# A change to a kernel

A Trainium2 kernel in raw Bass. Each change is traced through the code before it is run; then its result is given, and at the end why.

## The kernel

This version passes the check below. Parts that the changes do not touch are left out, as marked.

~~~python
from contextlib import ExitStack
import concourse.bass as bass
from concourse import mybir
ALU = mybir.AluOpType
ACT = mybir.ActivationFunctionType
AX = mybir.AxisListType
F32 = mybir.dt.float32
I32 = mybir.dt.int32
P = 128
NODES, D = 1250, 512
KC = D // P
NODE_ROWS = 125
NODE_TILES = NODES // NODE_ROWS
EDGES, EF = 20000, 128
EDGE_ROWS = 125
PADS = P - EDGE_ROWS
EDGE_TILES = EDGES // EDGE_ROWS
SUPER = 4
SUPERS = EDGE_TILES // SUPER
PLACES = EDGE_TILES * P
SPAN = PLACES // P
HEADS = 16
HEAD = D // HEADS
HALF = EDGE_TILES // 2
# ... lines 25 to 34 left out
assert NODE_TILES * NODE_ROWS == NODES and EDGE_TILES * EDGE_ROWS == EDGES and SUPERS * SUPER == EDGE_TILES
assert SUM_ROWS >= NODES + P
class Chain:
    def __init__(self, eng, sem, base=0):
        self.eng, self.sem, self.base, self.n = eng, sem, base, 0
    def __call__(self, instruction):
        self.n += 1
        instruction.then_inc(self.sem, 1)
        self.eng.wait_ge(self.sem, self.base + self.n)
class Memory:
    def __init__(self, nc, ctx, prefix):
        self.nc, self.ctx, self.prefix = nc, ctx, prefix
    def sb(self, name, shape, dtype=F32):
        return self.ctx.enter_context(self.nc.sbuf_tensor(f"{self.prefix}_{name}", shape, dtype))
    def ps(self, name, shape=(P, D)):
        return self.ctx.enter_context(self.nc.psum_tensor(f"{self.prefix}_{name}", list(shape), F32))
    def sem(self, name):
        return self.ctx.enter_context(self.nc.semaphore(f"{self.prefix}_{name}"))
def row_bc(vector):
    return vector.partition_broadcast(P)
def col(vector):
    return vector.rearrange("(c p) -> p c", p=P)
def reciprocal_root(dve, link, var, root, out, tmp):
    link(dve.reciprocal(out, root))
    link(dve.tensor_tensor(tmp, out, out, ALU.mult))
    link(dve.tensor_tensor(tmp, tmp, var, ALU.mult))
    link(dve.tensor_scalar(tmp, tmp, -0.5, 1.5, ALU.mult, ALU.add))
    link(dve.tensor_tensor(out, out, tmp, ALU.mult))
RECIPROCAL_ROOT_LINKS = 5
def wait_here(eng, passed):
    eng.sem_inc(passed, 1)
def prepare_weights(nc, w, keep, dram):
    with ExitStack() as ctx:
        m = Memory(nc, ctx, "prep")
        cT_h = m.sb("cT_h", [P, 2, KC, D])
        cT_e = m.sb("cT_e", [P, 2, KC, EF])
        mean = m.sb("mean", [P, 3, 5])
        b_mean = m.sb("b_mean", [P, 3])
        b_col = m.sb("b_col", [P, 2, KC])
        rows_i = m.sb("rows_i", [HALF, 2, 2, EDGE_ROWS], I32)
        rows = m.sb("rows", [HALF, 2, 2, P])
        pad_i = m.sb("pad_i", [HALF, 2, P], I32)
        zero = m.sb("zero", [P, SUM_W])
# ... lines 78 to 84 stand in the diff
        pT = [m.ps(f"pT{i}") for i in range(2)]
        pE = [m.ps(f"pE{i}") for i in range(2)]
        pQ = m.ps("pQ")
        pG = m.ps("pG")
        pI = m.ps("pI")
        loaded = [m.sem(f"loaded_{x}") for x in "kvq"]
        small = m.sem("small_loaded")
        idx_loaded = m.sem("idx_loaded")
        consts = m.sem("consts")
        pool_own = m.sem("pool_own")
        dve_own = m.sem("dve_own")
        centred = m.sem("centred")
        turned = m.sem("turned")
# ... lines 98 to 108 left out
        GROUPS = EDGE_TILES // 16
        block = ctx.enter_context(nc.Block())
        @block.sync
        def _(sp):
            for n, (x, tiles) in enumerate(nets):
                sp.dma_start(keep.w1[x][:, :, :], w[f"h{x}_W1"].rearrange("(r p) n -> p r n", p=P)).then_inc(loaded[n], 16)
            sp.dma_start(keep.x[:, :, :], w["x"].rearrange("(t p) n -> p t n", p=NODE_ROWS)).then_inc(keep.x_loaded, 16)
            sp.wait_ge(rows_ready, 2)
            for half in range(2):
                sp.dma_start(dram.dst_rows[half * HALF:(half + 1) * HALF, :], rows[:, half, 1, :]).then_inc(stored, 16)
            sp.wait_ge(stored, 32)
            for g in range(GROUPS):
                if g >= 2:
                    sp.wait_ge(drow_used, g - 1)
                src = dram.dst_rows[16 * g:16 * g + 16, :].rearrange("t p -> (t p)").partition_broadcast(P)
                sp.dma_start(drow[:, g % 2, :, :].rearrange("p t e -> p (t e)"), src).then_inc(drow_in[g % 2], 16)
            sp.wait_ge(zeroed, SUM_TABLES * 16)
        @block.scalar
        def _(act):
            for half in range(2):
                for i, name in enumerate(("src", "dst")):
                    act.dma_start(rows_i[:, half, i, :],
                                  w[name].rearrange("(h t p) -> h t p", h=2, p=EDGE_ROWS)[half]).then_inc(idx_loaded, 16)
            for x, _ in nets:
                act.dma_start(keep.b1[x][:, :], row_bc(w[f"h{x}_b1"])).then_inc(small, 16)
                act.dma_start(keep.be[x][:, :], col(w[f"h{x}_be"]), allow_slow_non_contiguous=True).then_inc(small, 16)
            for n, (x, _) in enumerate(nets[:2]):
# ... lines 136 to 140 left out
            act.wait_ge(consts, 1)
            for t in range(SUM_TABLES):
                act.dma_start(dram.sums[t].rearrange("(p r) f -> p r f", r=SUM_ROWS // P),
                              zero[:, :].unsqueeze(1).to_broadcast([P, SUM_ROWS // P, SUM_W])).then_inc(zeroed, 16)
            for n in range(2):
                for c in range(KC):
                    k = n * KC + c
                    act.wait_ge(turned, k + 1)
                    act.activation(cT_h[:, n, c, :], pT[k % 2][:, :], ACT.Copy).then_inc(turned_sb, 1)
                    act.activation(cT_e[:, n, c, :], pE[k % 2][:, 0:EF], ACT.Copy).then_inc(turned_sb, 1)
                act.wait_ge(products, n + 1)
                act.activation(keep.w_p[:, n, :, :], pQ[:, :].rearrange("p (r n) -> p r n", r=KC), ACT.Copy, scale=2.0)\
                   .then_inc(products_sb, 1)
                act.activation(keep.gram[:, n, :], pG[:, 0:EF], ACT.Copy).then_inc(products_sb, 1)
                act.activation(keep.b_p[:, n, :], pG[:, EF:2 * EF], ACT.Copy, scale=2.0).then_inc(products_sb, 1)
        @block.gpsimd
        def _(pool):
            pool.memset(zero[:, :], 0.0).then_inc(consts, 1)
            pool.memset(keep.ident[:, :], 0.0).then_inc(pool_own, 1)
            pool.memset(earlier[:, :], 1.0).then_inc(pool_own, 1)
            pool.wait_ge(pool_own, 2)
            pool.affine_select(out=keep.ident[:, :], in_=keep.ident[:, :], compare_op=ALU.not_equal, fill=1.0,
                               base=0, pattern=[[-1, P]], channel_multiplier=1).then_inc(consts, 1)
            pool.affine_select(out=earlier[:, :], in_=earlier[:, :], compare_op=ALU.is_gt, fill=0.0,
                               base=0, pattern=[[-1, P]], channel_multiplier=1).then_inc(consts, 1)
# ... lines 166 to 179 stand in the diff
            for i in range(2):
                dve.tensor_copy(rows[:, :, i, 0:EDGE_ROWS], rows_i[:, :, i, :]).then_inc(rows_ready, 1)
            dve.wait_ge(small, 13 * 16)
            for n, (x, tiles) in enumerate(nets):
                dve.wait_ge(loaded[n], 16)
                w1 = keep.w1[x]
                link(dve.tensor_reduce(mean[:, n, 0:tiles], w1[:, :, :], AX.X, ALU.add))
                link(dve.tensor_scalar(mean[:, n, 0:tiles], mean[:, n, 0:tiles], -1.0 / D, None, ALU.mult))
                for r in range(tiles):
                    link(dve.tensor_scalar(w1[:, r, :], w1[:, r, :], mean[:, n, r:r + 1], None, ALU.add))
                link(dve.tensor_reduce(b_mean[:, n:n + 1], keep.b1[x][:, :], AX.X, ALU.add))
                link(dve.tensor_scalar(b_mean[:, n:n + 1], b_mean[:, n:n + 1], -1.0 / D, None, ALU.mult))
                link(dve.tensor_scalar(keep.b1[x][:, :], keep.b1[x][:, :], b_mean[:, n:n + 1], None, ALU.add))
                if n < 2:
                    link(dve.tensor_scalar(b_col[:, n, :], b_col[:, n, :], b_mean[:, n:n + 1], None, ALU.add))
                    dve.tensor_tensor(keep.w1e[x][:, :], w1[:, 4, :], keep.g[x][:, :], ALU.mult).then_inc(centred, 1)
# ... lines 196 to 198 left out
            link(dve.tensor_copy(keep.dst_f[:, :].rearrange("p (h t) -> p h t", h=2), turned_rows[:, 1, :, :]))
            link(dve.tensor_scalar(flag[:, :], keep.dst_f[:, :], float(NODES), None, ALU.is_lt))
            link(dve.tensor_tensor(fill[:, :], flag[:, :], keep.dst_f[:, :], ALU.mult))
            link(dve.tensor_copy(keep.dst_i[:, :], fill[:, :]))
            for g in range(GROUPS):
                dve.wait_ge(drow_in[g % 2], 16 * (g // 2 + 1))
                mine = keep.dst_f[:, 16 * g:16 * g + 16].unsqueeze(2).to_broadcast([P, 16, P])
                mm = dve.tensor_tensor(same[:, :, :], drow[:, g % 2, :, :], mine, ALU.is_equal)
                mm.then_inc(drow_used, 1)
# ... lines 208 to 224 stand in the diff
                    k = 2 * i + half
                    mm = pe.transpose(pI[:, k * HALF:(k + 1) * HALF], rows[:, half, i, :], keep.ident[0:HALF, 0:HALF])
            mm.then_inc(rows_turned, 1)
            for n in range(2):
                x = nets[n][0]
                pe.wait_ge(centred, n + 1)
                for c in range(KC):
# ... lines 232 to 234 left out
                    for r in range(KC):
                        pe.transpose(pT[k % 2][:, r * P:(r + 1) * P], keep.w1[x][:, r, c * P:(c + 1) * P], keep.ident[:, :])
                    pe.transpose(pE[k % 2][:, 0:EF], keep.w1[x][:, 4, c * P:(c + 1) * P], keep.ident[:, :]).then_inc(turned, 1)
# ... lines 238 to 246 left out
                for c in range(KC):
                    mm = pe.matmul(pG[:, EF:2 * EF], b_col[:, n, c:c + 1].to_broadcast([P, P]), cT_e[:, n, c, :],
                                   start=(c == 0), stop=(c == KC - 1))
                mm.then_inc(products, 1)
def node_tables(nc, w, keep, dram):
    with ExitStack() as ctx:
        m = Memory(nc, ctx, "node")
        R = NODE_ROWS
# ... lines 255 to 271 left out
        pH = m.ps("pH")
        pF = [m.ps(f"pF{i}") for i in range(3)]
        pP = m.ps("pP")
        pT = m.ps("pT")
        pQ = m.ps("pQ")
        w2_loaded = m.sem("w2_loaded")
        own = m.sem("dve_own")
# ... lines 279 to 296 left out
        block = ctx.enter_context(nc.Block())
        @block.sync
        def _(sp):
            sp.dma_start(w2q[:, :, :], w["hq_W2"].rearrange("(r p) n -> p r n", p=P)).then_inc(w2_loaded, 16)
            with sp.Fori(0, NODE_TILES) as i:
                rows = bass.ds(i * R, R)
                sp.wait_ge(rows_ready, i + 1)
                for n in range(2):
                    sp.dma_start(dram.table[n][rows, :], row[:, n, :]).then_inc(rows_stored, 16)
                sp.wait_ge(q_ready, i + 1)
                sp.dma_start(dram.query[rows, :], q_row[:, :]).then_inc(q_stored, 16)
            sp.wait_ge(rows_stored, NODE_TILES * 32)
            sp.wait_ge(q_stored, NODE_TILES * 16)
        @block.vector
        def _(dve):
            dve.memset(row[:, :, :], 0.0).then_inc(own, 1)
            dve.wait_ge(own, 1)
            dve.wait_ge(keep.x_loaded, 16)
            with dve.Fori(0, NODE_TILES) as i:
                link = Chain(dve, own, i * LINKS + 1)
# ... lines 317 to 324 left out
                dve.tensor_scalar(h[:, :], x, mv[:, 0:1], rstd[:, 0:1], ALU.subtract, ALU.mult).then_inc(h_ready, 1)
# ... lines 326 to 333 left out
                dve.tensor_scalar(q_norm[:, :], first[:, 2, :], rstd[:, 1:2], None, ALU.mult).then_inc(q_normed, 1)
# ... lines 335 to 337 left out
                for n, net in enumerate("kv"):
                    link(dve.tensor_tensor(row[:, n, 0:D], first[:, n, :], keep.g[net][0:R, :], ALU.mult))
                    link(dve.tensor_tensor(row[:, n, T_P:T_P + EF], pP[0:R, n * EF:(n + 1) * EF], keep.b_p[0:R, n, :], ALU.add))
                    link(dve.tensor_scalar(row[:, n, T_SQ:T_SQ + 1], sumsq[:, n:n + 1], EPS, None, ALU.add))
                dve.sem_inc(rows_ready, 1)
# ... lines 343 to 345 left out
                link(dve.tensor_tensor(q_bias[:, :], q_row[:, 0:D], keep.b2k[0:R, :], ALU.mult))
                link(dve.tensor_reduce(q_row[:, D:Q_W], q_bias[:, :].rearrange("p (h d) -> p h d", h=HEADS), AX.X, ALU.add))
                dve.sem_inc(q_ready, 1)
                assert link.n == LINKS
        @block.scalar
        def _(act):
            with act.Fori(0, NODE_TILES) as i:
                act.wait_ge(var_ready, 2 * i + 1)
                act.activation(root[:, 0:1], var[:, 0:1], ACT.Sqrt).then_inc(root_ready, 1)
                act.wait_ge(h_turned, i + 1)
                act.wait_ge(kept, 2 * i)
                act.activation(hT[:, :, :], pH[:, 0:KC * R].rearrange("p (c r) -> p c r", c=KC), ACT.Copy).then_inc(hT_ready, 1)
                for k, n in enumerate((2, 0, 1)):
                    act.wait_ge(first_sb, 3 * i + k + 1)
                    act.activation(square[:, n, :], first[:, n, :], ACT.Square, scale=D ** -0.5,
                                   accum_out=sumsq[:, n:n + 1]).then_inc(squared, 1)
                    if n == 2:
                        act.wait_ge(var_ready, 2 * i + 2)
                        act.activation(root[:, 1:2], var[:, 1:2], ACT.Sqrt).then_inc(root_ready, 1)
                act.wait_ge(q_turned, i + 1)
                for c in range(KC):
                    act.activation(qT[:, c, :], pT[:, c * R:(c + 1) * R], ACT.Relu, bias=keep.be["q"][:, c:c + 1],
                                   scale=keep.g_col_q[:, c:c + 1]).then_inc(qT_ready, 1)
        @block.gpsimd
        def _(pool):
            with pool.Fori(0, NODE_TILES) as i:
                pool.wait_ge(h_ready, i + 1)
                wait_here(pool, keep.pool_passed)
                pool.tensor_copy(keep.h[:, bass.ds(i, 1), :].rearrange("p a n -> p (a n)"), h[:, :]).then_inc(kept, 1)
                pool.wait_ge(hT_ready, i + 1)
                wait_here(pool, keep.pool_passed)
                pool.tensor_copy(keep.hT[:, :, bass.ds(i * R, R)], hT[:, :, :]).then_inc(kept, 1)
        @block.tensor
        def _(pe):
            pe.wait_ge(w2_loaded, 16)
            with pe.Fori(0, NODE_TILES) as i:
                pe.wait_ge(h_ready, i + 1)
                for c in range(KC):
                    mm = pe.transpose(pH[:, c * R:(c + 1) * R], h[:, c * P:(c + 1) * P], keep.ident[0:R, 0:R])
                mm.then_inc(h_turned, 1)
                pe.wait_ge(hT_ready, i + 1)
                pe.wait_ge(own, i * LINKS)
                for n, net in ((2, "q"), (0, "k"), (1, "v")):
                    for c in range(KC):
                        mm = pe.matmul(pF[n][0:R, :], hT[:, c, :], keep.w1[net][:, c, :], start=(c == 0), stop=(c == KC - 1))
                for n in range(2):
                    for c in range(KC):
                        mm = pe.matmul(pP[0:R, n * EF:(n + 1) * EF], hT[:, c, :], keep.w_p[:, n, c, :],
                                       start=(c == 0), stop=(c == KC - 1))
                mm.then_inc(first_done, 1)
                pe.wait_ge(q_normed, i + 1)
                for c in range(KC):
                    mm = pe.transpose(pT[:, c * R:(c + 1) * R], q_norm[:, c * P:(c + 1) * P], keep.ident[0:R, 0:R])
                mm.then_inc(q_turned, 1)
                pe.wait_ge(qT_ready, KC * (i + 1))
# ... lines 401 to 406 stand in the diff
    side_w = HEADS if values else Q_W
    with ExitStack() as ctx:
        m = Memory(nc, ctx, f"edge_{net}")
        w2 = m.sb("w2", [P, KC, D])
        ef = [m.sb(f"ef{s}", [P, SUPER, EF]) for s in range(2)]
        table = [m.sb(f"table{s}", [P, SUPER, TABLE_W]) for s in range(2)]
        side = [m.sb(f"side{s}", [P, SUPER, side_w]) for s in range(2)]
        src_at = [m.sb(f"src_at{s}", [P, SUPER], I32) for s in range(2)]
        side_at = [m.sb(f"side_at{s}", [P, SUPER], I32) for s in range(2)]
        out_at = [m.sb(f"out_at{s}", [P, SUPER], I32) for s in range(2)]
# ... lines 417 to 435 left out
        pT = m.ps("pT")
        pG = m.ps("pG")
        pH = [m.ps(f"pH{b}") for b in range(2)]
        pL = [m.ps(f"pL{b}") for b in range(2)]
        if values:
            pS = m.ps("pS")
            pD = m.ps("pD")
# ... lines 443 to 451 left out
        pool_own = m.sem("pool_own")
        own = m.sem("dve_own")
# ... lines 454 to 477 left out
        block = ctx.enter_context(nc.Block())
        @block.sync
        def _(sp):
            sp.dma_start(w2[:, :, :], w[f"h{net}_W2"].rearrange("(r p) n -> p r n", p=P)).then_inc(w2_loaded, 16)
            sp.wait_ge(cleared, 2)
            with sp.Fori(0, PAIRS) as i:
                for s in range(2):
                    j = 2 * i + s
                    sp.wait_ge(efT_n_turned, 2 * i)
                    sp.dma_start(ef[s][0:EDGE_ROWS, :, :],
                                 w["edge_attr_128"][bass.ds(j * (SUPER * EDGE_ROWS), SUPER * EDGE_ROWS), :]
                                 .rearrange("(t p) f -> p t f", t=SUPER)).then_inc(ef_in[s], 16)
                    if values:
                        sp.wait_ge(front_done, 2 * i)
                        sp.dma_start(drow[s][:, :, :].rearrange("p t e -> p (t e)"),
                                     dram.dst_rows[bass.ds(j * SUPER, SUPER), :].rearrange("t p -> (t p)").partition_broadcast(P))\
                          .then_inc(drow_in[s], 16)
            for t in range(SUPER):
                sp.wait_ge(out_done[t], 16 * SUPERS)
        @block.gpsimd
        def _(pool):
            for s in range(2):
                pool.memset(ef[s][:, :, :], 0.0).then_inc(cleared, 1)
            def gather(i, s):
                j = 2 * i + s
                cols = bass.ds(j * SUPER, SUPER)
                pool.tensor_copy(src_at[s][:, :], keep.src_i[:, cols]).then_inc(pool_own, 1)
                pool.tensor_copy(side_at[s][:, :], (keep.place_i if values else keep.dst_i)[:, cols]).then_inc(pool_own, 1)
                pool.tensor_copy(out_at[s][:, :], (keep.sum_i if values else keep.place_i)[:, cols]).then_inc(pool_own, 1)
                pool.wait_ge(pool_own, 3 * j + 3)
# ... lines 508 to 539 left out
        @block.scalar
        def _(act):
            def copy_efT(i, s):
# ... lines 543 to 545 left out
                act.activation(efT[:, :], pT[:, :], ACT.Copy).then_inc(efT_ready, 1)
# ... lines 547 to 549 left out
            def copy_efT_n(i, s):
                act.wait_ge(efT_n_turned, 2 * i + s + 1)
                act.activation(efT_n[:, :], pT[:, :], ACT.Copy).then_inc(efT_n_ready, 1)
            def copy_sum(i, s, t):
# ... lines 554 to 556 left out
                act.activation(out[s][:, t, 0:D], pS[:, :], ACT.Copy).then_inc(sum_copied, 1)
                act.activation(out[s][:, t, D:SUM_W], pD[:, 0:HEADS], ACT.Copy).then_inc(sum_copied, 1)
                act.wait_ge(sum_copied, 2 * (SUPER * j + t + 1))
                act.sem_inc(out_ready, 1)
# ... lines 561 to 582 left out
        @block.vector
        def _(dve):
# ... lines 585 to 587 left out
            def front(i, s, link, others):
# ... lines 589 to 594 left out
                link(dve.tensor_tensor(cross[:, :, :], cross[:, :, :], ef[s][:, :, :], ALU.mult))
                link(dve.tensor_reduce(tmp[:, :], cross[:, :, :], AX.X, ALU.add))
                link(dve.scalar_tensor_tensor(out=var[:, :], in0=tmp[:, :], scalar=1.0 / D,
                                              in1=table[s][:, :, T_SQ:T_SQ + 1].rearrange("p t a -> p (t a)"),
                                              op0=ALU.mult, op1=ALU.add))
# ... lines 600 to 603 left out
                for t in range(SUPER):
                    dve.tensor_scalar(diag[:, t, :], keep.ident[:, :], rstd[:, t:t + 1], None, ALU.mult).then_inc(diag_ready, 1)
                if values:
                    link(dve.tensor_copy(dcol[s][:, :], keep.dst_f[:, bass.ds(j * SUPER, SUPER)]))
                    dve.wait_ge(drow_in[s], 16 * (i + 1))
                    for t in range(SUPER):
                        e = dve.tensor_scalar(equal[s][:, t, :], drow[s][:, t, :], dcol[s][:, t:t + 1], None, ALU.is_equal)
                    e.then_inc(front_done, 1)
                else:
                    for t in range(SUPER):
                        dve.wait_ge(out_done[t], 16 * others)
                    dve.tensor_copy(out[s][:, :, HEADS:HEADS + 1].rearrange("p t a -> p (t a)"),
                                    keep.dst_f[:, bass.ds(j * SUPER, SUPER)]).then_inc(front_done, 1)
            def logits(i, s, t, link):
                j = 2 * i + s
                link(dve.tensor_tensor(product[:, :], pL[t % 2][:, :], side[s][:, t, 0:D], ALU.mult))
                dve.sem_inc(second_used, 1)
                link(dve.tensor_reduce(logit[:, :], product[:, :].rearrange("p (h d) -> p h d", h=HEADS), AX.X, ALU.add))
                link(dve.tensor_tensor(out[s][:, t, 0:HEADS], logit[:, :], side[s][:, t, D:Q_W], ALU.add))
                dve.wait_ge(front_done, j + 1)
                dve.sem_inc(out_ready, 1)
            def weigh(i, s, t):
                j = 2 * i + s
                dve.wait_ge(sum_done, SUPER * j + max(t - 1, 0))
                heads = side[s][:, t, :].unsqueeze(2).to_broadcast([P, HEADS, HEAD])
                dve.tensor_tensor(weighted[t % 2][:, 0:D].rearrange("p (h d) -> p h d", h=HEADS),
                                  pL[t % 2][:, :].rearrange("p (h d) -> p h d", h=HEADS), heads, ALU.mult)\
                   .then_inc(second_used, 1)
                dve.tensor_copy(weighted[t % 2][:, D:SUM_W], side[s][:, t, :]).then_inc(weighted_ready, 1)
            def body(i, s, nxt):
                j = 2 * i + s
                link = Chain(dve, own, j * LINKS + FRONT + 1)
# ... lines 636 to 646 left out
            if values:
                dve.sem_inc(own, 1)
            else:
                for s in range(2):
                    z = dve.memset(out[s][:, :, :], 0.0)
                z.then_inc(own, 1)
            dve.wait_ge(own, 1)
            front(0, 0, Chain(dve, own, 1), 0)
            rolled(dve, body)
        @block.tensor
        def _(pe):
            def turn_ef(i, s):
                pe.wait_ge(ef_in[s], 16 * (i + 1))
                for t in range(SUPER):
                    mm = pe.transpose(pT[:, t * P:(t + 1) * P], ef[s][:, t, :], keep.ident[:, :])
# ... lines 662 to 668 left out
            def turn_ef_n(i, s):
                pe.wait_ge(diag_ready, SUPER * (2 * i + s + 1))
                for t in range(SUPER):
                    mm = pe.matmul(pT[:, t * P:(t + 1) * P], ef[s][:, t, :], diag[:, t, :], start=True, stop=True)
# ... lines 673 to 725 left out
def segment_softmax(nc, keep, dram):
    with ExitStack() as ctx:
# ... lines 728 to 732 left out
        lead = m.sb("lead", [P, SPAN])
# ... lines 734 to 742 left out
        through = m.sb("through", [HEADS, P])
# ... lines 744 to 749 left out
        own = m.sem("own")
        ends_ready = m.sem("ends_ready")
        turned = m.sem("turned")
# ... lines 753 to 757 left out
        block = ctx.enter_context(nc.Block())
        @block.sync
        def _(sp):
            sp.dma_start(place[:, :, :], dram.logits.rearrange("(p j) f -> p j f", p=P)).then_inc(loaded, 16)
            sp.wait_ge(expo_ready, 1)
            sp.dma_start(dram.expo.rearrange("(p j) f -> p j f", p=P), expo[:, :, :]).then_inc(stored, 16)
            sp.wait_ge(stored, 16)
        @block.scalar
        def _(act):
            act.wait_ge(less, 1)
            act.activation(expo[:, :, :], expo[:, :, :], ACT.Exp, scale=HEAD ** -0.5).then_inc(expo_ready, 1)
        @block.vector
        def _(dve):
# ... lines 771 to 790 left out
            dve.tensor_copy(ends[:, 3, :], dest[:, SPAN - 1:SPAN].to_broadcast([P, HEADS])).then_inc(ends_ready, 1)
            dve.wait_ge(turned, 1)
# ... lines 793 to 818 left out
        def _(pe):
            pe.wait_ge(ends_ready, 1)
            for k in range(4):
                mm = pe.transpose(pA[0:HEADS, k * P:(k + 1) * P], ends[:, k, :], keep.ident[:, :])
            mm.then_inc(turned, 1)
            pe.wait_ge(carry_ready, 1)
            for k in range(2):
                mm = pe.transpose(pB[:, k * HEADS:(k + 1) * HEADS], carry[:, k, :], keep.ident[0:HEADS, 0:HEADS])
            mm.then_inc(carried, 1)
def node_output(nc, w, keep, dram):
    with ExitStack() as ctx:
        m = Memory(nc, ctx, "outp")
        R = NODE_ROWS
# ... lines 832 to 870 left out
        total = m.sb("total", [R, 1])
# ... lines 872 to 879 left out
        pC = m.ps("pC")
# ... lines 881 to 884 left out
        own = m.sem("own")
# ... lines 886 to 913 left out
        block = ctx.enter_context(nc.Block())
        @block.sync
        def _(sp):
            def load(to, of):
                sp.dma_start(to, of, allow_slow_non_contiguous=True).then_inc(loaded, 16)
            load(w1[:, :, :], w["no_W1"].rearrange("(r p) n -> p r n", p=P))
            load(w2[:, :, :], w["no_W2"].rearrange("(r p) n -> p r n", p=P))
            load(ws[:, :, :], w["Ws"].rearrange("(r p) n -> p r n", p=P))
            load(bs[:, :], row_bc(w["bs"]))
            load(b1[:, :], row_bc(w["no_b1"]))
            load(b2[:, :], row_bc(w["no_b2"]))
            load(b2v[:, :], row_bc(w["hv_b2"]))
            load(g_col[:, :], col(w["no_g"]))
            load(be_col[:, :], col(w["no_be"]))
            load(eb2[:, :], w["b2"])
            with sp.Fori(0, NODE_TILES) as i:
                sp.wait_ge(sums_used, i)
                for t in range(SUM_TABLES):
                    sp.dma_start(sums[:, t, :], dram.sums[t][bass.ds(i * R, R), :]).then_inc(sums_in, 16)
        @block.gpsimd
        def _(pool):
            pool.iota(order_i[:, :], [[-1, EXPERTS]], base=EXPERTS, channel_multiplier=0).then_inc(order_ready, 1)
            with pool.Fori(0, NODE_TILES) as i:
                pool.wait_ge(first_done, i)
                wait_here(pool, keep.pool_passed)
                pool.tensor_copy(hT[:, :, :], keep.hT[:, :, bass.ds(i * R, R)]).then_inc(hT_ready, 1)
                pool.wait_ge(zT_ready, i + 1)
                wait_here(pool, keep.pool_passed)
                pool.tensor_copy(keep.hT[:, :, bass.ds(i * R, R)], zT[:, :, :]).then_inc(zT_kept, 1)
        @block.vector
        def _(dve):
            link = Chain(dve, own)
# ... lines 946 to 948 left out
            link(dve.tensor_reduce(w_mean[:, :], w1[:, :, :], AX.X, ALU.add))
            link(dve.tensor_scalar(w_mean[:, :], w_mean[:, :], -1.0 / D, None, ALU.mult))
            for r in range(2 * KC):
                link(dve.tensor_scalar(w1[:, r, :], w1[:, r, :], w_mean[:, r:r + 1], None, ALU.add))
            link(dve.tensor_reduce(b_mean[:, :], b1[:, :], AX.X, ALU.add))
            link(dve.tensor_scalar(b_mean[:, :], b_mean[:, :], -1.0 / D, None, ALU.mult))
            link(dve.tensor_scalar(b1[:, :], b1[:, :], b_mean[:, :], None, ALU.add))
            assert link.n == SETUP
            dve.sem_inc(ready, 1)
            with dve.Fori(0, NODE_TILES) as i:
                link = Chain(dve, own, i * LINKS + SETUP)
# ... lines 960 to 965 left out
                link(dve.tensor_scalar(some[:, :], den, 0.0, None, ALU.is_gt))
# ... lines 967 to 969 left out
                link(dve.tensor_tensor(att[:, :].rearrange("p (h d) -> p h d", h=HEADS),
                                       sums[:, 0, 0:D].rearrange("p (h d) -> p h d", h=HEADS),
                                       den.unsqueeze(2).to_broadcast([R, HEADS, HEAD]), ALU.mult))
                dve.sem_inc(sums_used, 1)
                link(dve.tensor_tensor(bias_v[:, :].rearrange("p (h d) -> p h d", h=HEADS),
                                       b2v[0:R, :].rearrange("p (h d) -> p h d", h=HEADS),
                                       some[:, :].unsqueeze(2).to_broadcast([R, HEADS, HEAD]), ALU.mult))
# ... lines 977 to 983 left out
                dve.tensor_scalar(normed[:, :], first[:, :], rstd[:, 0:1], None, ALU.mult).then_inc(normed_ready, 1)
# ... lines 985 to 994 left out
                dve.tensor_scalar(z[:, :], x1[:, :], mv[:, 0:1], rstd[:, 1:2], ALU.subtract, ALU.mult).then_inc(z_ready, 1)
                dve.wait_ge(routed, i + 1)
                link(dve.tensor_tensor(scores[:, :], pR[0:R, 0:EXPERTS], bs[0:R, :], ALU.add))
                link(dve.tensor_reduce(top[:, :], scores[:, :], AX.X, ALU.max))
                dve.tensor_scalar(neg_top[:, :], top[:, :], -1.0, None, ALU.mult).then_inc(top_ready, 1)
                link(dve.scalar_tensor_tensor(out=chosen[:, :], in0=scores[:, :], scalar=top[:, 0:1], in1=order[0:R, :],
                                              op0=ALU.is_equal, op1=ALU.mult))
                link(dve.tensor_reduce(top[:, :], chosen[:, :], AX.X, ALU.max))
                link(dve.tensor_scalar(chosen[:, :], chosen[:, :], top[:, 0:1], None, ALU.is_equal))
                dve.wait_ge(expo_ready, i + 1)
                link(dve.reciprocal(total[:, :], total[:, :]))
                link(dve.tensor_scalar(coef[:, :], chosen[:, :], total[:, 0:1], None, ALU.mult))
                dve.sem_inc(coef_ready, 1)
                link(dve.tensor_copy(keep.coef[:, :, tile], coef[:, :].unsqueeze(2)))
                dve.wait_ge(coef_turned, i + 1)
                link(dve.tensor_copy(coefT[:, :], pC[0:EXPERTS, 0:R]))
                dve.sem_inc(coefT_ready, 1)
# ... lines 1012 to 1014 left out
        @block.scalar
        def _(act):
            with act.Fori(0, NODE_TILES) as i:
                act.wait_ge(att_turned, i + 1)
                act.activation(attT[:, :, :], pA[:, 0:KC * R].rearrange("p (c r) -> p c r", c=KC), ACT.Copy)\
# ... lines 1020 to 1033 left out
                act.activation(zT[:, :, :], pZ[:, 0:KC * R].rearrange("p (c r) -> p c r", c=KC), ACT.Copy)\
                   .then_inc(zT_ready, 1)
                act.wait_ge(top_ready, i + 1)
                act.activation(expo[:, :], scores[:, :], ACT.Exp, bias=neg_top[:, 0:1], accum_out=total[:, :])\
                   .then_inc(expo_ready, 1)
        @block.tensor
        def _(pe):
            def turn(to, of):
                for c in range(KC):
                    mm = pe.transpose(to[:, c * R:(c + 1) * R], of[:, c * P:(c + 1) * P], keep.ident[0:R, 0:R])
                return mm
            pe.wait_ge(ready, 1)
            with pe.Fori(0, NODE_TILES) as i:
                pe.wait_ge(att_ready, i + 1)
                turn(pA, att).then_inc(att_turned, 1)
# ... lines 1049 to 1056 left out
                turn(pN, normed).then_inc(norm_turned, 1)
# ... lines 1058 to 1062 left out
                turn(pZ, z).then_inc(z_turned, 1)
# ... lines 1064 to 1068 left out
                pe.transpose(pC[0:EXPERTS, 0:R], coef[:, :], keep.ident[0:R, 0:R]).then_inc(coef_turned, 1)
                pe.wait_ge(coefT_ready, i + 1)
                pe.matmul(pB[0:R, :], coefT[:, :], eb2[:, :], start=True, stop=True).then_inc(bias_done, 1)
def experts(nc, w, keep, out):
    with ExitStack() as ctx:
        m = Memory(nc, ctx, "ffn")
        R = NODE_ROWS
# ... lines 1076 to 1081 left out
        pH = [m.ps(f"pH{b}") for b in range(2)]
        pY = [m.ps(f"pY{b}") for b in range(3)]
# ... lines 1084 to 1091 left out
        block = ctx.enter_context(nc.Block())
        @block.sync
        def _(sp):
            with sp.Fori(0, EXPERTS // 2) as i:
                for s in range(2):
                    e = bass.ds(2 * i + s, 1)
                    sp.wait_ge(out_done, 2 * i * NODE_TILES)
                    sp.dma_start(w1[s][:, :, :], w["W1"][e, :, :].rearrange("a (r p) n -> p (a r) n", p=P)).then_inc(w_in[s], 16)
                    sp.dma_start(w2[s][:, :, :], w["W2"][e, :, :].rearrange("a (r p) n -> p (a r) n", p=P)).then_inc(w_in[s], 16)
                    sp.dma_start(b1[s][:, :], w["b1"][e, :].rearrange("a (c p) -> p (a c)", p=P),
                                 allow_slow_non_contiguous=True).then_inc(w_in[s], 16)
            sp.wait_ge(added, EXPERTS * NODE_TILES)
            sp.dma_start(out.rearrange("(t p) n -> p t n", p=R), keep.x[:, :, :]).then_inc(stored, 16)
            sp.wait_ge(stored, 16)
        @block.scalar
        def _(act):
            with act.Fori(0, EXPERTS // 2) as i:
                for s in range(2):
                    for g, (t0, n) in enumerate(GROUPS):
                        k = (2 * i + s) * NG + g
                        if g == 2:
                            act.wait_ge(out_done, (2 * i + s) * NODE_TILES + 4)
                        else:
                            act.wait_ge(out_done, (2 * i + s) * NODE_TILES)
                        for f in range(FC):
                            act.wait_ge(hid_done, k * FC + f + 1)
                            act.activation(hid[g % 2][:, f, 0:n * R], pH[f][:, 0:n * R], ACT.Gelu, bias=b1[s][:, f:f + 1])\
                               .then_inc(hid_ready, 1)
        @block.vector
        def _(dve):
            with dve.Fori(0, EXPERTS // 2) as i:
                for s in range(2):
                    e = 2 * i + s
                    dve.tensor_copy(coef[s][:, :].unsqueeze(1), keep.coef[:, bass.ds(e, 1), :]).then_inc(coef_ready, 1)
                    dve.wait_ge(coef_ready, e + 1)
                    dve.wait_ge(added, e * NODE_TILES)
                    for t in range(NODE_TILES):
                        dve.wait_ge(out_done, e * NODE_TILES + t + 1)
                        dve.scalar_tensor_tensor(out=keep.x[:, t, :], in0=pY[t % 3][0:R, :], scalar=coef[s][:, t:t + 1],
                                                 in1=keep.x[:, t, :], op0=ALU.mult, op1=ALU.add).then_inc(added, 1)
        @block.tensor
        def _(pe):
# ... lines 1134 to 1157 left out
class Tables:
    def __init__(self, nc):
        def table(name, shape):
            return nc.dram_tensor(name, shape, F32, kind="Internal").ap()
        self.dst_rows = table("dst_rows", [EDGE_TILES, P])
        self.table = [table(f"first_layer_{x}", [NODES, TABLE_W]) for x in "kv"]
        self.query = table("query", [NODES, Q_W])
# ... lines 1165 to 1167 left out
class Keep:
    def __init__(self, m):
        self.ident = m.sb("ident", [P, P])
        self.x = m.sb("x", [NODE_ROWS, NODE_TILES, D])
        self.h = m.sb("h", [NODE_ROWS, NODE_TILES, D])
        self.hT = m.sb("hT", [P, KC, NODES])
        self.coef = m.sb("coef", [NODE_ROWS, EXPERTS, NODE_TILES])
        self.src_i = m.sb("src_i", [P, EDGE_TILES], I32)
        self.dst_i = m.sb("dst_i", [P, EDGE_TILES], I32)
# ... lines 1177 to 1182 stand in the diff
        self.x_loaded = m.sem("x_loaded")
        self.pool_passed = m.sem("pool_passed")
        self.dve_passed = m.sem("dve_passed")
    def for_nodes(self, m):
        self.w1 = {x: m.sb(f"w1_{x}", [P, 4 if x == "q" else 5, D]) for x in "kvq"}
        self.b1 = {x: m.sb(f"b1_{x}", [P, D]) for x in "kvq"}
        self.g = {x: m.sb(f"g_{x}", [P, D]) for x in "kv"}
# ... lines 1190 to 1193 left out
        self.b_p = m.sb("b_p", [P, 2, EF])
def build(nc, w, out):
    dram = Tables(nc)
    with ExitStack() as ctx:
        keep = Keep(Memory(nc, ctx, "keep"))
        with ExitStack() as early:
# ... lines 1200 to 1205 stand in the diff
        node_output(nc, w, keep, dram)
        experts(nc, w, keep, out)
_GNN = [f"{x}_{y}" for x in ("hk", "hv", "hq", "no") for y in ("W1", "b1", "g", "be", "W2", "b2")]
_FFN = ["Ws", "bs", "W1", "b1", "W2", "b2"]
_NAMES = {"x": "x", "src": "src", "dst": "dst", "edge_attr_128": "edge_attr_128",
          **{f"L0_gnn_{x}": x for x in _GNN}, **{f"L0_ffn_{x}": x for x in _FFN}}
def kernel(**inputs):
# ... lines 1213 to 1222 left out
    out = nc.dram_tensor("out_0", (NODES, D), _mybir.dt.float32, kind="ExternalOutput").ap()
# ... lines 1224 to 1226 left out
~~~

## The check

Each version is built for the chip and then run in the instruction-level simulator with its race detector on. The run must end, and the outputs must be finite and agree with the reference within bounds. A version can fail by a data race, a semaphore race, a deadlock, NaN or inf, wrong values, a read of memory that it has not written, or a refusal by the build. The simulator fills memory that was never written with NaN and refuses most reads of bytes that still belong to an earlier tile.

## Change 1, to the kernel above

~~~diff
--- before.py
+++ after.py
@@ -78,7 +78,7 @@
         earlier = m.sb("earlier", [P, P])
         drow = m.sb("drow", [P, 2, 16, P])
         same = m.sb("same", [P, 16, P])
-        in_rank = m.sb("in_rank", [P, EDGE_TILES])
+        lead = m.sb("lead", [P, EDGE_TILES])
         flag = m.sb("flag", [P, EDGE_TILES])
         fill = m.sb("fill", [P, EDGE_TILES])
         fill_i = m.sb("fill_i", [P, EDGE_TILES], I32)
@@ -166,14 +166,12 @@
             for half in range(2):
                 pool.iota(pad_i[:, half, :], [[1, P]], base=NODES - EDGE_ROWS + PADS * HALF * half,
                           channel_multiplier=PADS).then_inc(consts, 1)
-            pool.iota(keep.place_i[:, :], [[PADS, EDGE_TILES]], base=EDGES - EDGE_ROWS, channel_multiplier=1).then_inc(pool_own, 1)
-            pool.wait_ge(pool_own, 3)
-            pool.iota(keep.place_i[0:EDGE_ROWS, :], [[EDGE_ROWS, EDGE_TILES]], base=0, channel_multiplier=1).then_inc(pool_own, 1)
+            pool.iota(keep.place_i[:, :], [[PADS, EDGE_TILES]], base=EDGES - EDGE_ROWS, channel_multiplier=1).then_inc(consts, 1)
             pool.iota(fill_i[:, :], [[0, EDGE_TILES]], base=NODES, channel_multiplier=1).then_inc(consts, 1)
         @block.vector
         def _(dve):
             link = Chain(dve, dve_own)
-            dve.wait_ge(consts, 6)
+            dve.wait_ge(consts, 7)
             dve.wait_ge(idx_loaded, 64)
             link(dve.memset(rows[:, :, 0, :], 0.0))
             link(dve.tensor_copy(rows[:, :, 1, :], pad_i[:, :, :]))
@@ -208,17 +206,17 @@
                 dve.wait_ge(drow_used, g + 1)
                 link(dve.tensor_tensor(same[:, :, :], same[:, :, :],
                                        earlier[:, :].unsqueeze(1).to_broadcast([P, 16, P]), ALU.mult))
-                link(dve.tensor_reduce(in_rank[:, 16 * g:16 * g + 16], same[:, :, :], AX.X, ALU.add))
-            link(dve.tensor_scalar(fill[:, :], in_rank[:, :], 0.0, None, ALU.is_equal))
+                link(dve.tensor_reduce(keep.in_rank[:, 16 * g:16 * g + 16], same[:, :, :], AX.X, ALU.add))
+            link(dve.tensor_scalar(fill[:, :], keep.in_rank[:, :], 0.0, None, ALU.is_equal))
             link(dve.tensor_tensor(flag[:, :], flag[:, :], fill[:, :], ALU.mult))
             link(dve.tensor_copy(fill[:, :], fill_i[:, :]))
-            link(dve.tensor_tensor(in_rank[:, :], keep.dst_f[:, :], fill[:, :], ALU.subtract))
-            link(dve.tensor_tensor(in_rank[:, :], in_rank[:, :], flag[:, :], ALU.mult))
-            link(dve.tensor_tensor(in_rank[:, :], in_rank[:, :], fill[:, :], ALU.add))
-            link(dve.tensor_copy(keep.sum_i[:, :], in_rank[:, :]))
+            link(dve.tensor_tensor(lead[:, :], keep.dst_f[:, :], fill[:, :], ALU.subtract))
+            link(dve.tensor_tensor(lead[:, :], lead[:, :], flag[:, :], ALU.mult))
+            link(dve.tensor_tensor(lead[:, :], lead[:, :], fill[:, :], ALU.add))
+            link(dve.tensor_copy(keep.sum_i[:, :], lead[:, :]))
         @block.tensor
         def _(pe):
-            pe.wait_ge(consts, 6)
+            pe.wait_ge(consts, 7)
             pe.wait_ge(rows_ready, 2)
             for i in range(2):
                 for half in range(2):
@@ -401,6 +399,135 @@
                 for c in range(KC):
                     mm = pe.matmul(pQ[0:R, :], qT[:, c, :], w2q[:, c, :], start=(c == 0), stop=(c == KC - 1))
                 mm.then_inc(q_done, 1)
+def rank_edges(nc, keep):
+    with ExitStack() as ctx:
+        m = Memory(nc, ctx, "rank")
+        LOW = 32
+        HIGH = -(-NODES // LOW)
+        BANK = D // LOW
+        TURN = 4
+        R = EDGE_ROWS
+        count_i = m.sb("count_i", [P, HIGH + 1], I32)
+        bound = m.sb("bound", [P, HIGH + 1])
+        low_no = m.sb("low_no", [P, LOW])
+        before = m.sb("before", [HIGH, HIGH])
+        reached = m.sb("reached", [P, EDGE_TILES, HIGH + 1])
+        high = m.sb("high", [P, EDGE_TILES, HIGH])
+        high_no = m.sb("high_no", [P, EDGE_TILES])
+        low = m.sb("low", [P, EDGE_TILES, LOW])
+        counts = m.sb("counts", [HIGH, LOW, EDGE_TILES])
+        upto = m.sb("upto", [HIGH, LOW, EDGE_TILES])
+        start = m.sb("start", [HIGH, 1])
+        turned = [m.sb(f"turned{b}", [HIGH, TURN, R]) for b in range(2)]
+        found = m.sb("found", [P, EDGE_TILES])
+        base = reached[0:HIGH, :, 0:LOW]
+        pC = [m.ps(f"pC{b}") for b in range(2)]
+        pT = [m.ps(f"pT{b}") for b in range(2)]
+        pL = [m.ps(f"pL{b}") for b in range(2)]
+        pS = m.ps("pS")
+        own = m.sem("own")
+        consts = m.sem("consts")
+        pool_own = m.sem("pool_own")
+        high_ready = m.sem("high_ready")
+        low_ready = m.sem("low_ready")
+        counted = m.sem("counted")
+        counts_ready = m.sem("counts_ready")
+        total_ready = m.sem("total_ready")
+        start_done = m.sem("start_done")
+        base_ready = m.sem("base_ready")
+        turn_done = m.sem("turn_done")
+        turn_ready = m.sem("turn_ready")
+        looked = m.sem("looked")
+        read = m.sem("read")
+        block = ctx.enter_context(nc.Block())
+        @block.gpsimd
+        def _(pool):
+            pool.iota(count_i[:, :], [[1, HIGH + 1]], base=0, channel_multiplier=0).then_inc(consts, 1)
+            pool.memset(before[:, :], 1.0).then_inc(pool_own, 1)
+            pool.wait_ge(pool_own, 1)
+            pool.affine_select(out=before[:, :], in_=before[:, :], compare_op=ALU.is_gt, fill=0.0,
+                               base=0, pattern=[[1, HIGH]], channel_multiplier=-1).then_inc(consts, 1)
+        @block.vector
+        def _(dve):
+            link = Chain(dve, own)
+            dve.wait_ge(consts, 2)
+            link(dve.tensor_copy(low_no[:, :], count_i[:, 0:LOW]))
+            link(dve.tensor_copy(bound[:, :], count_i[:, :]))
+            link(dve.tensor_scalar(bound[:, :], bound[:, :], float(LOW), None, ALU.mult))
+            all_dst = keep.dst_f[:, :].unsqueeze(2).to_broadcast([P, EDGE_TILES, HIGH + 1])
+            link(dve.tensor_tensor(reached[:, :, :], all_dst, bound[:, :].unsqueeze(1).to_broadcast([P, EDGE_TILES, HIGH + 1]),
+                                   ALU.is_ge))
+            dve.tensor_tensor(high[:, :, :], reached[:, :, 0:HIGH], reached[:, :, 1:HIGH + 1], ALU.subtract).then_inc(high_ready, 1)
+            link(dve.tensor_reduce(high_no[:, :], reached[:, :, 1:HIGH + 1], AX.X, ALU.add))
+            link(dve.scalar_tensor_tensor(out=high_no[:, :], in0=high_no[:, :], scalar=-float(LOW), in1=keep.dst_f[:, :],
+                                          op0=ALU.mult, op1=ALU.add))
+            dve.tensor_tensor(low[:, :, :], high_no[:, :].unsqueeze(2).to_broadcast([P, EDGE_TILES, LOW]),
+                              low_no[:, :].unsqueeze(1).to_broadcast([P, EDGE_TILES, LOW]), ALU.is_equal).then_inc(low_ready, 1)
+            dve.wait_ge(counts_ready, EDGE_TILES // BANK)
+            flat = counts[:, :, :].rearrange("h l t -> h (l t)")
+            link(dve.tensor_tensor_scan(upto[:, :, :].rearrange("h l t -> h (l t)"), flat, flat, 0.0, ALU.add, ALU.max))
+            dve.sem_inc(total_ready, 1)
+            link(dve.tensor_tensor(upto[:, :, :], upto[:, :, :], counts[:, :, :], ALU.subtract))
+            dve.wait_ge(start_done, 1)
+            link(dve.tensor_copy(start[:, :], pS[0:HIGH, 0:1]))
+            dve.wait_ge(low_ready, 1)
+            dve.tensor_scalar(base, upto[:, :, :].rearrange("h l t -> h t l"), start[:, 0:1], None, ALU.add)\
+               .then_inc(base_ready, 1)
+            for g in range(EDGE_TILES // BANK):
+                tiles = slice(g * BANK, (g + 1) * BANK)
+                dve.wait_ge(looked, BANK * (g + 1))
+                dve.tensor_tensor(low[0:R, tiles, :], pL[g % 2][0:R, :].rearrange("p (t l) -> p t l", t=BANK),
+                                  low[0:R, tiles, :], ALU.mult).then_inc(read, 1)
+            dve.wait_ge(read, EDGE_TILES // BANK)
+            link(dve.tensor_reduce(found[0:R, :], low[0:R, :, :], AX.X, ALU.add))
+            link(dve.tensor_tensor(found[0:R, :], found[0:R, :], keep.in_rank[0:R, :], ALU.add))
+            link(dve.tensor_copy(keep.place_i[0:R, :], found[0:R, :]))
+        @block.scalar
+        def _(act):
+            for g in range(EDGE_TILES // BANK):
+                act.wait_ge(counted, g + 1)
+                act.activation(counts[:, :, g * BANK:(g + 1) * BANK].rearrange("h l t -> h t l"),
+                               pC[g % 2][0:HIGH, :].rearrange("h (t l) -> h t l", l=LOW), ACT.Copy).then_inc(counts_ready, 1)
+            for k in range(EDGE_TILES // TURN):
+                act.wait_ge(turn_done, k + 1)
+                if k >= 2:
+                    act.wait_ge(looked, TURN * (k - 1))
+                act.activation(turned[k % 2][:, :, :].rearrange("h t e -> h (t e)"), pT[k % 2][0:HIGH, 0:TURN * R], ACT.Copy)\
+                   .then_inc(turn_ready, 1)
+        @block.tensor
+        def _(pe):
+            pe.wait_ge(low_ready, 1)
+            pe.wait_ge(high_ready, 1)
+            for g in range(EDGE_TILES // BANK):
+                if g >= 2:
+                    pe.wait_ge(counts_ready, g - 1)
+                for k in range(BANK):
+                    t = g * BANK + k
+                    mm = pe.matmul(pC[g % 2][0:HIGH, k * LOW:(k + 1) * LOW], high[0:R, t, :], low[0:R, t, :],
+                                   start=True, stop=True)
+                mm.then_inc(counted, 1)
+            def turn(k):
+                if k >= 2:
+                    pe.wait_ge(turn_ready, k - 1)
+                for t in range(TURN):
+                    mm = pe.transpose(pT[k % 2][0:HIGH, t * R:(t + 1) * R], high[0:R, k * TURN + t, :], keep.ident[0:R, 0:R])
+                mm.then_inc(turn_done, 1)
+            turn(0)
+            pe.wait_ge(total_ready, 1)
+            pe.matmul(pS[0:HIGH, 0:1], before[:, :], upto[:, LOW - 1, EDGE_TILES - 1:EDGE_TILES], start=True, stop=True)\
+              .then_inc(start_done, 1)
+            pe.wait_ge(base_ready, 1)
+            for k in range(EDGE_TILES // TURN):
+                if k + 1 < EDGE_TILES // TURN:
+                    turn(k + 1)
+                pe.wait_ge(turn_ready, k + 1)
+                for t in range(TURN):
+                    tile = k * TURN + t
+                    bank = tile // BANK
+                    if tile % BANK == 0 and bank >= 2:
+                        pe.wait_ge(read, bank - 1)
+                    pe.matmul(pL[bank % 2][0:R, (tile % BANK) * LOW:(tile % BANK + 1) * LOW], turned[k % 2][:, t, :],
+                              base[:, tile, :], start=True, stop=True).then_inc(looked, 1)
 def edge_phase(nc, w, keep, dram, values):
     net = "v" if values else "k"
     n_net = int(values)
@@ -1177,6 +1304,7 @@
         self.dst_f = m.sb("dst_f", [P, EDGE_TILES])
         self.sum_i = m.sb("sum_i", [P, EDGE_TILES], I32)
         self.place_i = m.sb("place_i", [P, EDGE_TILES], I32)
+        self.in_rank = m.sb("in_rank", [P, EDGE_TILES])
         self.w1e = {x: m.sb(f"w1e_{x}", [P, D]) for x in "kv"}
         self.gram = m.sb("gram", [P, 2, EF])
         self.be = {x: m.sb(f"be_{x}", [P, KC]) for x in "kvq"}
@@ -1200,6 +1328,7 @@
             keep.for_nodes(Memory(nc, early, "early"))
             prepare_weights(nc, w, keep, dram)
             node_tables(nc, w, keep, dram)
+        rank_edges(nc, keep)
         edge_phase(nc, w, keep, dram, values=False)
         segment_softmax(nc, keep, dram)
         edge_phase(nc, w, keep, dram, values=True)
~~~

### Trace

1. The hunks, in order.
 - Prep: SBUF `in_rank` becomes `lead`, with the same shape.
 - Prep gpsimd: one full `keep.place_i` iota on `consts`; the `pool_own` wait for 3 and the 125-row iota go. The `dve` count becomes 7.
 - Prep vector: ranks go to `keep.in_rank`, later arithmetic to `lead`. The `pe` wait becomes 7.
 - New `rank_edges`: SBUF `count_i`, `bound`, `before`, `reached`, `high`, `low`, `counts`, `upto`, `start`, `turned`, `found`; alias `base` over `reached`; seven PSUM tensors `pC`, `pT`, `pL` (two each) and `pS`; fourteen semaphores.
 - `Keep` gains `in_rank`. `build` calls `rank_edges` after the `early` stack closes.

2. Prep counts. `consts` is raised by the zero memset, two affine_selects, two `pad_i` iotas, `place_i` and `fill_i`: 1+2+2+1+1 = 7. Both waits say 7. `pool_own` now reaches 2, and the printed wait on it is 2. The removed wait for 3 ordered the two overlapping `place_i` writes; only one remains.

3. Values in `place_i`. The iota gives 19875 + p + 3t. For p = 125, t = 0 that is 20000; for p = 127, t = 159 it is 20479 = PLACES − 1. Rows 0..124 hold wrong values until `link(dve.tensor_copy(keep.place_i[0:R, :], found[0:R, :]))` in `rank_edges`, which runs before the first `edge_phase`. Nothing printed reads those rows in between.

4. `lead` and `keep.in_rank`. All ten groups write `keep.in_rank[:, 16*g:16*g+16]` before the `fill` compare reads it. `lead` is first written by the subtract, then read. Each is linked.

5. Sizes. HIGH = 40, BANK = 16, TURN = 4, R = 125. Per partition: `reached` 26240 bytes, `high` 25600, `low`, `counts`, `upto` 20480 each, `turned` 4000, the small ones about 2000; about 119 KB. The printed `Keep` tensors are about 70 to 75 KB and the `early` ones are freed. A sum near 195 KB is well below 208 KiB; some `Keep` lines are left out. PSUM takes 7 of 8 banks, and a turn uses 4·125 = 500 of 512 columns.

6. One-hot construction. `bound` = 32h for h = 0..40. `high` is `reached[h] − reached[h+1]`, one-hot for dst < 1280. `high_no` sums h = 1..40, so dst = 70 gives 2, and 70 − 64 = 6 selects low 6. All real rows are below 1250. The `high` read of `reached` is unlinked: can `base` overwrite it early? PE waits `high_ready` before its matmuls, and the vector queue waits `start_done` from a later PE matmul, so the order is closed.

7. Count groups. For g = 0 and 1 there is no PE wait; for g = 2 `counts_ready` ≥ 1, meaning `pC[0]` is copied; for g = 9 `counts_ready` ≥ 8. ACT waits `counted` ≥ g+1. The matmul is K = 125, M = 40, N = 32 into `pC[0:40]`. Each is `start=True` on disjoint columns with nothing to accumulate, so clearing the written bits changes no data. The vector waits `counts_ready` ≥ 10.

8. The scan. With `flat` twice, add then max gives (state + c) max c = state + c, a running sum over (l, t). `upto[:, 31, 159]` is the row total. `before[p, m]` keeps 1 where m − p > 0, so the PE product is the exclusive sum over lower highs. The arithmetic is right if PE sees the total.

9. When does PE read that total? The vector code is
 `link(dve.tensor_tensor_scan(upto...))`
 `dve.sem_inc(total_ready, 1)`
 `link(dve.tensor_tensor(upto[:, :, :], upto[:, :, :], counts[:, :, :], ALU.subtract))`
 `dve.wait_ge(start_done, 1)`.
 The PE code is `pe.wait_ge(total_ready, 1)`, then `pe.matmul(pS[0:HIGH, 0:1], before[:, :], upto[:, LOW - 1, EDGE_TILES - 1:EDGE_TILES], ...).then_inc(start_done, 1)`. Once `total_ready` is 1, PE may read `upto[0:40, 31, 159]`, while the vector engine goes straight on to the subtract, which writes all 5120 columns of `upto`, that last one included.

10. Could any wait order these? The subtract's `link` waits only `own`, raised by the subtract itself. The preceding waits are `own` of the scan and `counts_ready` ≥ 10, neither of which follows the PE matmul. `start_done` is waited only after the subtract. Before its start matmul PE does not wait for `own` or anything after the subtract either. The Trainium skill's overview states that engines run in parallel and synchronise only through semaphores, and calls unsynchronised access to the same memory a real hazard. The read and write of those bytes are therefore unordered. If the write landed first, the total would lack the last count; the last element being written late makes the right value likely in practice, but orders nothing.

11. Turning and lookup. `turn(k)` for k = 2 waits `turn_ready` ≥ 1, for k = 39 ≥ 38. ACT waits `looked` ≥ 4(k−1) before reusing `turned[k % 2]`: at k = 2 this is 4, the four matmuls of k = 0. At tile 32 (bank 2) PE waits `read` ≥ 1, so `pL[0]` has been consumed. The vector waits `looked` ≥ 16(g+1), and at g = 0 PE goes on to bank 1. At tile 159 `looked` = 160, matching g = 9. No wait cycle appears: ACT finishes its count loop before the turns, and `turn(0)` needs only free `pT[0]`.

12. In-place `low` writes. PE's count reads of `low` precede `counted`, ACT's tenth copy and `counts_ready` = 10, so they are ordered. `read` ≥ 10 precedes the reduce. `pL` is the single PSUM input of that operation. `base` rows 0..39 are fully written before `base_ready`. Places come out as a permutation of 0..19999.

13. Weighing. Space, counts, shapes, initialisation and the remaining handshakes hold. The unresolved item is the overlap of PE's read of `upto` with the vector subtract over the same bytes. No schedule supplies an order between them, so the race detector is expected to report it, before any wrong value could matter. Forecast: a data race on `upto`.

Verdict before the run: it fails with a data race (chance of passing: 4 in 100).

### Result

The version failed with a data race.

~~~text
RaceCondition: Single-core race (core 0)
WRITE(rank_upto) without proper synchronization with prior op READ(rank_upto) which is PE instruction #577, but this WRITE is only synchronized with PE instructions through #572.
Prior Instruction I-1137 :  PE Matmult wait:S[rank_total_ready]>=1 out=[dt.float32@rank_pS_set:[[512, 40], [1, 1]]] in=[dt.float32@rank_upto_set+5119:[[5120, 40], [1, 1]], dt.float32@rank_before_set:[[40, 40], [1, 40]]] start_tensor_calc=True stop_tensor_calc=True tile_size=(64, 64) tile_position=(0, 0)  update:S[rank_start_done]++1
Current Instruction I-786 : DVE TensorTensor out=[dt.float32@rank_upto_set:[[5120, 40], [1, 5120]]] in=[dt.float32@rank_upto_set:[[5120, 40], [1, 5120]], dt.float32@rank_counts_set:[[5120, 40], [1, 5120]]] op=AluOpType.subtract  update:S[rank_own]++1
~~~

## Trying a fix

Steps 9 and 10 found this fault: the message's WRITE of `rank_upto` is the DVE subtract I-786, and the prior READ is the PE matmul I-1137 at column 5119. The subtract needs a wait for `start_done` in front; that matmul's increment already exists.

~~~diff
--- before.py
+++ after.py
@@ -468,6 +468,6 @@
             link(dve.tensor_tensor_scan(upto[:, :, :].rearrange("h l t -> h (l t)"), flat, flat, 0.0, ALU.add, ALU.max))
             dve.sem_inc(total_ready, 1)
+            dve.wait_ge(start_done, 1)
             link(dve.tensor_tensor(upto[:, :, :], upto[:, :, :], counts[:, :, :], ALU.subtract))
-            dve.wait_ge(start_done, 1)
             link(dve.tensor_copy(start[:, :], pS[0:HIGH, 0:1]))
             dve.wait_ge(low_ready, 1)
~~~

The PE matmul needs only `total_ready`, raised before the moved wait, and its earlier count and turn work needs nothing from the subtract, so no wait cycle arises. Its increment of `start_done` follows its read of `upto`, which orders the overwrite. No count or space changes. The remaining risk is a fault hidden behind the first, in the `low` updates, the `base` alias, the lookup handshakes or left-out lines; the printed waits appear to order them. Chance of passing: 87 in 100.

The patched version stopped with an error in the simulator.

~~~text
RuntimeError: Attempt to wait on semaphore #117 ffn_out_done but uncleared and last updated by prep_rows_turned
~~~

### A second try, on top of the first

The first fault is gone: the run passes the rank stage and stops in `experts` on a fault it hid. The message says `ffn_out_done` holds number 117, last raised by `prep_rows_turned` and never cleared; `sp.wait_ge(out_done, 2 * i * NODE_TILES)` reads that leftover count. Each stage takes new semaphores and no printed line clears any. Earlier stages drew no such message, so numbers are likely handed out afresh until they run out; the fourteen of `rank_edges` likely exhaust them. A repair can spend far fewer. The DVE steps fit on `own`, the ACT copies on one count, the PE steps on two and the Pool steps on one. Prep's `pool_own` and `turned` end at 2 and 2·KC = 8, so `Keep` can hold them for counting on. Three new ones remain, eleven fewer.

~~~diff
--- before.py
+++ after.py
@@ -92,8 +92,8 @@
         idx_loaded = m.sem("idx_loaded")
         consts = m.sem("consts")
-        pool_own = m.sem("pool_own")
+        pool_own = keep.prep_pool
         dve_own = m.sem("dve_own")
         centred = m.sem("centred")
-        turned = m.sem("turned")
+        turned = keep.prep_turned
         turned_sb = m.sem("turned_sb")
         products = m.sem("products")
@@ -427,29 +427,23 @@
         pS = m.ps("pS")
         own = m.sem("own")
-        consts = m.sem("consts")
-        pool_own = m.sem("pool_own")
-        high_ready = m.sem("high_ready")
-        low_ready = m.sem("low_ready")
-        counted = m.sem("counted")
-        counts_ready = m.sem("counts_ready")
-        total_ready = m.sem("total_ready")
-        start_done = m.sem("start_done")
-        base_ready = m.sem("base_ready")
-        turn_done = m.sem("turn_done")
-        turn_ready = m.sem("turn_ready")
+        copied = m.sem("copied")
         looked = m.sem("looked")
-        read = m.sem("read")
+        pool_own = keep.prep_pool
+        made = keep.prep_turned
+        MADE = 2 * KC
+        COUNTS = EDGE_TILES // BANK
+        LOW_DONE, SCAN_DONE, BASE_DONE = 8, 9, 12
         block = ctx.enter_context(nc.Block())
         @block.gpsimd
         def _(pool):
-            pool.iota(count_i[:, :], [[1, HIGH + 1]], base=0, channel_multiplier=0).then_inc(consts, 1)
+            pool.iota(count_i[:, :], [[1, HIGH + 1]], base=0, channel_multiplier=0).then_inc(pool_own, 1)
             pool.memset(before[:, :], 1.0).then_inc(pool_own, 1)
-            pool.wait_ge(pool_own, 1)
+            pool.wait_ge(pool_own, 4)
             pool.affine_select(out=before[:, :], in_=before[:, :], compare_op=ALU.is_gt, fill=0.0,
-                               base=0, pattern=[[1, HIGH]], channel_multiplier=-1).then_inc(consts, 1)
+                               base=0, pattern=[[1, HIGH]], channel_multiplier=-1).then_inc(pool_own, 1)
         @block.vector
         def _(dve):
             link = Chain(dve, own)
-            dve.wait_ge(consts, 2)
+            dve.wait_ge(pool_own, 5)
             link(dve.tensor_copy(low_no[:, :], count_i[:, 0:LOW]))
             link(dve.tensor_copy(bound[:, :], count_i[:, :]))
@@ -458,26 +452,25 @@
             link(dve.tensor_tensor(reached[:, :, :], all_dst, bound[:, :].unsqueeze(1).to_broadcast([P, EDGE_TILES, HIGH + 1]),
                                    ALU.is_ge))
-            dve.tensor_tensor(high[:, :, :], reached[:, :, 0:HIGH], reached[:, :, 1:HIGH + 1], ALU.subtract).then_inc(high_ready, 1)
+            link(dve.tensor_tensor(high[:, :, :], reached[:, :, 0:HIGH], reached[:, :, 1:HIGH + 1], ALU.subtract))
             link(dve.tensor_reduce(high_no[:, :], reached[:, :, 1:HIGH + 1], AX.X, ALU.add))
             link(dve.scalar_tensor_tensor(out=high_no[:, :], in0=high_no[:, :], scalar=-float(LOW), in1=keep.dst_f[:, :],
                                           op0=ALU.mult, op1=ALU.add))
-            dve.tensor_tensor(low[:, :, :], high_no[:, :].unsqueeze(2).to_broadcast([P, EDGE_TILES, LOW]),
-                              low_no[:, :].unsqueeze(1).to_broadcast([P, EDGE_TILES, LOW]), ALU.is_equal).then_inc(low_ready, 1)
-            dve.wait_ge(counts_ready, EDGE_TILES // BANK)
+            link(dve.tensor_tensor(low[:, :, :], high_no[:, :].unsqueeze(2).to_broadcast([P, EDGE_TILES, LOW]),
+                                   low_no[:, :].unsqueeze(1).to_broadcast([P, EDGE_TILES, LOW]), ALU.is_equal))
+            assert link.n == LOW_DONE
+            dve.wait_ge(copied, COUNTS)
             flat = counts[:, :, :].rearrange("h l t -> h (l t)")
             link(dve.tensor_tensor_scan(upto[:, :, :].rearrange("h l t -> h (l t)"), flat, flat, 0.0, ALU.add, ALU.max))
-            dve.sem_inc(total_ready, 1)
-            dve.wait_ge(start_done, 1)
+            assert link.n == SCAN_DONE
+            dve.wait_ge(looked, 1)
             link(dve.tensor_tensor(upto[:, :, :], upto[:, :, :], counts[:, :, :], ALU.subtract))
             link(dve.tensor_copy(start[:, :], pS[0:HIGH, 0:1]))
-            dve.wait_ge(low_ready, 1)
-            dve.tensor_scalar(base, upto[:, :, :].rearrange("h l t -> h t l"), start[:, 0:1], None, ALU.add)\
-               .then_inc(base_ready, 1)
+            link(dve.tensor_scalar(base, upto[:, :, :].rearrange("h l t -> h t l"), start[:, 0:1], None, ALU.add))
+            assert link.n == BASE_DONE
             for g in range(EDGE_TILES // BANK):
                 tiles = slice(g * BANK, (g + 1) * BANK)
-                dve.wait_ge(looked, BANK * (g + 1))
-                dve.tensor_tensor(low[0:R, tiles, :], pL[g % 2][0:R, :].rearrange("p (t l) -> p t l", t=BANK),
-                                  low[0:R, tiles, :], ALU.mult).then_inc(read, 1)
-            dve.wait_ge(read, EDGE_TILES // BANK)
+                dve.wait_ge(looked, BANK * (g + 1) + 1)
+                link(dve.tensor_tensor(low[0:R, tiles, :], pL[g % 2][0:R, :].rearrange("p (t l) -> p t l", t=BANK),
+                                       low[0:R, tiles, :], ALU.mult))
             link(dve.tensor_reduce(found[0:R, :], low[0:R, :, :], AX.X, ALU.add))
             link(dve.tensor_tensor(found[0:R, :], found[0:R, :], keep.in_rank[0:R, :], ALU.add))
@@ -486,45 +479,44 @@
         def _(act):
             for g in range(EDGE_TILES // BANK):
-                act.wait_ge(counted, g + 1)
+                act.wait_ge(made, MADE + g + 1)
                 act.activation(counts[:, :, g * BANK:(g + 1) * BANK].rearrange("h l t -> h t l"),
-                               pC[g % 2][0:HIGH, :].rearrange("h (t l) -> h t l", l=LOW), ACT.Copy).then_inc(counts_ready, 1)
+                               pC[g % 2][0:HIGH, :].rearrange("h (t l) -> h t l", l=LOW), ACT.Copy).then_inc(copied, 1)
             for k in range(EDGE_TILES // TURN):
-                act.wait_ge(turn_done, k + 1)
+                act.wait_ge(made, MADE + COUNTS + k + 1)
                 if k >= 2:
-                    act.wait_ge(looked, TURN * (k - 1))
+                    act.wait_ge(looked, TURN * (k - 1) + 1)
                 act.activation(turned[k % 2][:, :, :].rearrange("h t e -> h (t e)"), pT[k % 2][0:HIGH, 0:TURN * R], ACT.Copy)\
-                   .then_inc(turn_ready, 1)
+                   .then_inc(copied, 1)
         @block.tensor
         def _(pe):
-            pe.wait_ge(low_ready, 1)
-            pe.wait_ge(high_ready, 1)
+            pe.wait_ge(own, LOW_DONE)
             for g in range(EDGE_TILES // BANK):
                 if g >= 2:
-                    pe.wait_ge(counts_ready, g - 1)
+                    pe.wait_ge(copied, g - 1)
                 for k in range(BANK):
                     t = g * BANK + k
                     mm = pe.matmul(pC[g % 2][0:HIGH, k * LOW:(k + 1) * LOW], high[0:R, t, :], low[0:R, t, :],
                                    start=True, stop=True)
-                mm.then_inc(counted, 1)
+                mm.then_inc(made, 1)
             def turn(k):
                 if k >= 2:
-                    pe.wait_ge(turn_ready, k - 1)
+                    pe.wait_ge(copied, COUNTS + k - 1)
                 for t in range(TURN):
                     mm = pe.transpose(pT[k % 2][0:HIGH, t * R:(t + 1) * R], high[0:R, k * TURN + t, :], keep.ident[0:R, 0:R])
-                mm.then_inc(turn_done, 1)
+                mm.then_inc(made, 1)
             turn(0)
-            pe.wait_ge(total_ready, 1)
+            pe.wait_ge(own, SCAN_DONE)
             pe.matmul(pS[0:HIGH, 0:1], before[:, :], upto[:, LOW - 1, EDGE_TILES - 1:EDGE_TILES], start=True, stop=True)\
-              .then_inc(start_done, 1)
-            pe.wait_ge(base_ready, 1)
+              .then_inc(looked, 1)
+            pe.wait_ge(own, BASE_DONE)
             for k in range(EDGE_TILES // TURN):
                 if k + 1 < EDGE_TILES // TURN:
                     turn(k + 1)
-                pe.wait_ge(turn_ready, k + 1)
+                pe.wait_ge(copied, COUNTS + k + 1)
                 for t in range(TURN):
                     tile = k * TURN + t
                     bank = tile // BANK
                     if tile % BANK == 0 and bank >= 2:
-                        pe.wait_ge(read, bank - 1)
+                        pe.wait_ge(own, BASE_DONE + bank - 1)
                     pe.matmul(pL[bank % 2][0:R, (tile % BANK) * LOW:(tile % BANK + 1) * LOW], turned[k % 2][:, t, :],
                               base[:, tile, :], start=True, stop=True).then_inc(looked, 1)
@@ -1310,4 +1302,6 @@
         self.be = {x: m.sb(f"be_{x}", [P, KC]) for x in "kvq"}
         self.x_loaded = m.sem("x_loaded")
+        self.prep_pool = m.sem("prep_pool")
+        self.prep_turned = m.sem("prep_turned")
         self.pool_passed = m.sem("pool_passed")
         self.dve_passed = m.sem("dve_passed")
~~~

Eleven fewer semaphores should leave `experts` with numbers no stage has raised, and each old wait maps to one count: `low` is link 8, the scan 9, `base` 12. The start matmul shifts `looked` by one. New risks are a left-out increment of prep's `turned` or `pool_own`, a shared count judged a semaphore race, and an allocator that works differently or runs short by more than eleven. The printed counts and waits make these moderate. Chance of passing: 77 in 100.

The patched version passed the check.

The pass confirms that the moved wait and the shorter semaphore list work together in the simulator; the patched version was not run on a chip. The patch cures both faults, though what exhausts the numbers is inferred. The wait the try quotes is a guess too: the message names no line, and ACT also waits on `out_done`. The subtract no longer overlaps PE's read, and new links hold DVE after `high` and each lookup multiply. `Memory.sem` still clears nothing.

## Why change 1 failed

Engines are ordered only by semaphores, and unsynchronised access to the same memory is a real hazard: so states the Trainium skill's architecture overview. Nothing protected these lines before the change, because `upto` and these two users of it came in with it. A wait that follows the consumer's read has to stand before the in-place update, as the moved wait on PE's start matmul now does.

A chip is exposed too. If element 5119 is written first, the total lacks `counts[:, 31, 159]`, and the `start` of later high groups comes out too small wherever that count is nonzero. How often the timing allows this is not run.

The second fault has its own rule. A wait for at least a count presumes a known starting value, so a number that an earlier stage raised has to be cleared before another name takes it, or not be handed out again. Before the change `experts` likely still received unused numbers.

The trace in hindsight. The forecast was right about the first fault. Steps 9 and 10 decided it: they name the exact element, the whole-tensor subtract and the `start_done` wait placed too late. The recounts hold: 7 increments of `consts`, 14 semaphores, 20479 as the last place, and about 119 KB for the new SBUF tensors. Step 5's "about 70 to 75 KB" for `Keep` rests on left-out lines, since the value of `EXPERTS` is not printed. Step 10's remark that the right value is "likely in practice" is also a guess, not run.

Step 1 counts the fourteen semaphores, but the space check of step 5 weighs only SBUF and PSUM, so the trace did not foresee the stop in `experts`, and step 13 goes too far in saying that space holds and that the overlap is the one unresolved item. Step 1's list of new SBUF tensors also leaves out `low_no` and `high_no`. The first try's run got past the race and showed it. The patched version keeps every tensor that the change added. Its pass settles the space doubt and, within the simulator, the handshakes of steps 7, 11 and 12, there with merged counts. It does not show how many semaphores the kernel may still add.

To carry over. When a producer signals another engine and then updates the same tensor in place, look for a wait that follows the consumer's read and stands before the update; a wait on the consumer's completion placed after the update does not protect it. When a change adds a stage, count its semaphores as well as its bytes and banks, and check whether leftover counts are cleared.
